# A change to a kernel

A Trainium2 kernel in raw Bass. Each change is traced through the code before it is run; then its result is given, and at the end why.

## The inputs

From the reference program:

~~~python
kernel_name = 'mk_xattn_seq_d2_seqx_r4_e4fad8'
~~~

The reference program's inputs, by name, type and shape:

~~~text
x: float32 [4, 512, 320]
ctx_2048: float32 [4, 512, 512]
fside_S_0: float32 [512]
L0_xattn_Wq: float32 [320, 320]
L0_xattn_Wk: float32 [320, 512]
L0_xattn_Wv: float32 [320, 512]
L0_xattn_Wk_ip: float32 [320, 512]
L0_xattn_Wv_ip: float32 [320, 512]
L0_xattn_Wo: float32 [320, 320]
L0_xattn_bo: float32 [320]
L1_xattn_W_q: float32 [320, 320]
L1_xattn_W_k: float32 [512, 320]
L1_xattn_W_v: float32 [512, 320]
L1_xattn_W_k_ip: float32 [512, 320]
L1_xattn_W_v_ip: float32 [512, 320]
L1_xattn_W_out: float32 [320, 320]
L1_xattn_b_out: float32 [320]
~~~

## The kernel

This version passes the check below. Parts that the changes do not touch are left out, as marked.

~~~python
from contextlib import ExitStack
import concourse.bass as bass
from concourse import mybir
ACT = mybir.ActivationFunctionType
ALU = mybir.AluOpType
AX = mybir.AxisListType
F32 = mybir.dt.float32
F32R = mybir.dt.float32r
P = 128
BATCH, S, C, E, T = 4, 512, 320, 512, 512
HEADS, D = 20, 16
PAIRS = HEADS // 2
TEXT0 = 77
IPN = 4
TEXT1 = T - IPN
SCALE = float(D) ** -0.5
SEM_SCALE = 0.5
EPS = 1e-12
SC = S // P
TB = T // P
EB = E // P
CB = [P, P, C - 2 * P]
CBN = len(CB)
PART = D
SCORE_ROWS = 3 * PART
SHIFT_ROW = 64
SHIFT_ROWS = 33
ALL_ROWS = SHIFT_ROW + SHIFT_ROWS
SLOT_LOADS = 6 * 16
V0W = 2 * (D + 1)
GA = T - P
GW = GA + D
GN = TEXT1 - P
# ... lines 34 to 58 stand in the diff
def build(nc, xT, ctxT, mask, wq0, wk0, wv0, wki0, wvi0, wo0, bo0, wq1, wk1, wv1, wki1, wvi1, wo1, bo1, outT):
    with ExitStack() as ctx:
        def sb(name, shape, dt=F32):
            return ctx.enter_context(nc.sbuf_tensor(name, shape, dt))
        def sem(name):
            return ctx.enter_context(nc.semaphore(name))
        scratch = {n: nc.dram_tensor(f"parts_{n}", [2, HEADS, D, S], F32, kind="Internal").ap()
                   for n in ("k0", "q0", "k1", "q1")}
        w_small = {n: sb(f"w_{n}", [P, CBN, C]) for n in ("q0", "o0", "q1", "o1")}
        w_big = {n: sb(f"w_{n}", [P, EB, C]) for n in ("k0", "v0", "ki0", "vi0", "k1", "v1", "ki1", "vi1")}
        bias_o = [sb(f"bias_o{l}", [P, CBN]) for l in range(2)]
        mask_sb = sb("mask_sb", [P, SC])
        ctx_sb = sb("ctx_sb", [P, EB, T])
        x_sb = sb("x_sb", [P, CBN, S])
        x1_sb = sb("x1_sb", [P, CBN, S])
        ident = sb("ident", [P, P])
        ident_r = sb("ident_r", [P, P], F32R)
        ones = sb("ones", [P, P])
        pick = sb("pick", [IPN, IPN, P])
        ip_rows = sb("ip_rows", [P, 1])
        v0_sb = sb("v0_sb", [P, TB, HEADS, V0W])
        v1_sb = sb("v1_sb", [P, TB, C])
# ... lines 81 to 86 stand in the diff
        k_slot = [[sb(f"k_slot{l}{p}", [ALL_ROWS, T], F32R) for p in range(2)] for l in range(2)]
        row_max = [[sb(f"row_max{l}{p}", [P, SC, SHIFT_ROWS], F32R) for p in range(2)] for l in range(2)]
        probsT = [sb(f"probsT{p}", [P, TB, S]) for p in range(2)]
        probs = [sb(f"probs{p}", [P, SC, S]) for p in range(2)]
        parts_q = sb("parts_q", [P, 2, CBN, S])
# ... lines 92 to 94 left out
        out_all = sb("out_all", [P, HEADS * SC * V0W])
        o0_all = out_all[:, :].rearrange("p (h c w) -> p h c w", h=HEADS, c=SC)
        o1_all = out_all[:, 0:HEADS * SC * OUT1].rearrange("p (h c w) -> p h c w", h=HEADS, c=SC)
        sz_all = sb("sz_all", [P, HEADS, SC, SZW])
# ... lines 99 to 104 stand in the diff
        ip_norm2 = sb("ip_norm2", [P, IPN])
        rip = sb("rip", [P, IPN])
        fused = sb("fused", [P, nd, IPN])
# ... lines 108 to 117 stand in the diff
        ps_b = ctx.enter_context(nc.psum_tensor("ps_b", [P, 512], F32))
        ps_m = ctx.enter_context(nc.psum_tensor("ps_m", [P, 512], F32))
        ring = [ps_s[:, 0, :], ps_s[:, 1, :], ps_t[:, 0, :], ps_t[:, 1, :]]
        weights_in = sem("weights_in")
        filled, built = sem("filled"), sem("built")
        ident_r_in = sem("ident_r_in")
        dve_consts_in = sem("dve_consts_in")
        ctx_in, x_in = sem("ctx_in"), sem("x_in")
        job_done = sem("job_done")
        freed = {"A": sem("freed_by_act"), "D": sem("freed_by_dve")}
        high_in = sem("high_in")
        ip_sq_in = sem("ip_sq_in")
        gram_copied = sem("gram_copied")
        stored = {n: sem(f"stored_{n}") for n in scratch}
        y_out = sem("y_out")
        passed = sem("passed")
        heads_ready = sem("heads_ready")
        chain = sem("chain")
        ask_root, root_in = sem("ask_root"), sem("root_in")
        ask_exp, exp_in = sem("ask_exp"), sem("exp_in")
        slots_in = [[sem(f"slots_in{l}{p}") for p in range(2)] for l in range(2)]
        s_half = [sem(f"s_half{l}") for l in range(2)]
        max_half = [sem(f"max_half{l}") for l in range(2)]
        maxT_done = [sem(f"maxT_done{l}") for l in range(2)]
# ... lines 142 to 147 stand in the diff
        p_chunk = sem("p_chunk")
        v_in = sem("v_in")
# ... lines 150 to 165 stand in the diff
            with eng.Fori(0, PAIRS - 1) as pair:
                step(b, 2 * pair, 0, True, True, True)
# ... lines 168 to 176 stand in the diff
            for n, src in (("q0", wq0), ("o0", wo0), ("q1", wq1), ("o1", wo1)):
                sp.dma_start(w_small[n][:, 0:2, :], src[0:2 * P, :].rearrange("(k p) n -> p k n", p=P)).then_inc(weights_in, 16)
                sp.dma_start(w_small[n][0:CB[2], 2, :], src[2 * P:C, :]).then_inc(weights_in, 16)
            for l, src in ((0, bo0), (1, bo1)):
                for m in range(CBN):
                    sp.dma_start(bias_o[l][0:CB[m], m:m + 1], src[m * P:m * P + CB[m], :]).then_inc(weights_in, 16)
            sp.dma_start(mask_sb[:, :], mask).then_inc(weights_in, 16)
            def store(b, name):
                for part in range(2):
                    dst = scratch[name][part, :, :, :].rearrange("h d s -> (h d) s")
                    sp.dma_start(dst[0:2 * P, :].rearrange("(k p) s -> p k s", p=P),
                                 parts[name][part][:, 0:2, :]).then_inc(stored[name], 16)
                    sp.dma_start(dst[2 * P:C, :], parts[name][part][0:CB[2], 2, :]).then_inc(stored[name], 16)
            def load_slots(b, l, n, par):
                qs, ks = scratch[f"q{l}"], scratch[f"k{l}"]
                sp.wait_ge(pt_half[l], 2 * (HEADS * b + n - 1) + CREDIT)
                for i, (qp, kp) in enumerate(((0, 0), (0, 1), (1, 0))):
                    rows = slice(PART * i, PART * i + PART)
                    sp.dma_start(q_slot[par][rows, :].bitcast(F32), qs[qp, n, :, :]).then_inc(slots_in[l][par], 16)
                    sp.dma_start(k_slot[l][par][rows, :].bitcast(F32), ks[kp, n, :, :]).then_inc(slots_in[l][par], 16)
            def load_all(b, l):
# ... lines 198 to 220 stand in the diff
            nc.gpsimd.memset(pick[:, :, :], 0.0).then_inc(filled, 1)
            nc.gpsimd.memset(ones[:, :], 1.0).then_inc(filled, 1)
            nc.gpsimd.memset(out_all[:, 0:1], 0.0).then_inc(out_moved, CREDIT)
            pool.wait_ge(filled, 3)
            nc.gpsimd.affine_select(out=ident[:, :], in_=ident[:, :], compare_op=ALU.not_equal, fill=1.0, base=0,
# ... lines 226 to 232 stand in the diff
                        pool.wait_ge(max_half[1], 2 * (g + 2) + half + 1 + CREDIT)
                        pool.sem_inc(passed, 1)
                        nc.gpsimd.tensor_scalar_mul(exp_bias[par][:, 2 * half:2 * half + 2],
                                                    row_max[1][par][:, 2 * half:2 * half + 2, 0].bitcast(F32), -SCALE)\
                            .then_inc(bias_in, 1)
                if use:
                    pool.wait_ge(z_done, SC * (g + 1) + CREDIT)
                    pool.sem_inc(passed, 1)
                    nc.gpsimd.tensor_copy(o1_all[:, n, :, 0:OUT1 - 2], head_out[par][:, :, 0:OUT1 - 2]).then_inc(out_moved, 1)
                if scores:
                    nc.gpsimd.tensor_copy(gram[par][:, :, GA:GW], v1_sb[:, :, :].rearrange("p t (h d) -> p t h d", d=D)[:, :, n + 2, :])\
                        .then_inc(v_in, 1)
# ... lines 245 to 251 stand in the diff
                    lo = P * max(i, 1) - P
                    last = nc.gpsimd.tensor_copy(gram[1][:, i, lo:GA], gram[0][:, i, lo:GA])
# ... lines 254 to 265 stand in the diff
                wait_job(act, b, name, m)
                nc.scalar.activation(parts[name][0][0:CB[m], m, :].bitcast(F32R), bank(name, m)[0:CB[m], :],
                                     ACT.Copy).then_inc(high_in, 1)
            def shift(b, l, n, par):
# ... lines 270 to 294 stand in the diff
                            act.wait_ge(bias_in, 2 * (g + 2) + c // 2 + 1)
                        act.wait_ge(z_done, SC * g + c + 1 + CREDIT) if use else None
# ... lines 297 to 346 stand in the diff
            nc.vector.memset(v0_sb[:, :, :, :], 0.0)
            nc.vector.memset(ip_rows[:, :], 1.0)
            nc.vector.memset(dump[:, 8:9], 0.0).then_inc(chain, 1)
# ... lines 350 to 358 left out
            nc.vector.memset(v0_sb[0:TEXT0, 0, :, 2 * D + 1:V0W], 0.0).then_inc(dve_consts_in, 1)
# ... lines 360 to 362 left out
            def link(b, ins):
                links[0] += 1
                ins.then_inc(chain, 1)
# ... lines 366 to 373 stand in the diff
                if scores:
                    for half in range(2):
                        cs = slice(2 * half, 2 * half + 2)
                        dve.wait_ge(s_half[0], 2 * (HEADS * b + n + 2) + half + 1)
# ... lines 378 to 383 stand in the diff
                    cs = slice(2 * half, 2 * half + 2)
                    if half == 0:
                        dve.wait_ge(sz_moved, g + 1) if use else None
                    dve.wait_ge(s_half[1], 2 * (g + 2) + half + 1)
                    nc.vector.tensor_copy(sz[par][:, cs, 0:IPN], ps_s[:, :, TEXT1:T])
                    nc.vector.tensor_reduce(out=row_max[1][par][:, cs, 0:1], in_=ps_s[:, :, 0:TEXT1], axis=AX.X,
                                            op=ALU.max).then_inc(max_half[1], 1)
# ... lines 391 to 399 left out
                for c in range(SC):
                    last = nc.vector.tensor_tensor_reduce(out=probs[par][:, c, 0:P], in0=ps_b[:, P * c:P * c + P], in1=probs[par][:, c, 0:P],
                                                          scale=1.0, scalar=0.0, op0=ALU.mult, op1=ALU.add,
                                                          accum_out=out[:, c, NB:NB + 1])
                last.then_inc(zb_done, 1)
                for c in range(SC):
                    dve.wait_ge(w_done, SC * g + c + 1)
                    nc.vector.tensor_copy(out[:, c, 0:IPN + D], ps_w[c % 2][:, GN:GW])
                    nc.vector.tensor_tensor_reduce(out=probs[par][:, c, P:TEXT1], in0=ps_w[c % 2][:, 0:GN], in1=probs[par][:, c, P:TEXT1],
                                                   scale=1.0, scalar=0.0, op0=ALU.mult, op1=ALU.add,
# ... lines 410 to 434 stand in the diff
                zr = stat[:, :, 0:2]
                link(b, nc.vector.reciprocal(zr, o0.rearrange("p n (a w) -> p n a w", a=2)[:, :, :, D]))
                nc.vector.tensor_tensor(wide[0], o0[:, :, 0:D], stat[:, :, 0:1].to_broadcast([P, nd, D]), ALU.mult)
                link(b, nc.vector.tensor_tensor(wide[1], o0[:, :, D + 1:2 * D + 1], stat[:, :, 1:2].to_broadcast([P, nd, D]), ALU.mult))
# ... lines 439 to 451 stand in the diff
                o1 = out_all[:, 0:nd * OUT1].rearrange("p (n w) -> p n w", w=OUT1)
                szf = sz_all[:, :, :, :].rearrange("p h c w -> p (h c) w")
                rz, n2, rn = stat[:, :, 2:3], stat[:, :, 3:4], stat[:, :, 4:5]
# ... lines 455 to 484 left out
                for i in range(IPN):
                    for c in range(SC):
                        last = nc.vector.tensor_tensor(w4[1][:, :, c, :], f4[:, :, c, i:i + 1].to_broadcast([P, HEADS, D]),
                                                       vr[:, i, :, :], ALU.mult)
# ... lines 489 to 503 stand in the diff
            pe.wait_ge(ident_r_in, 1)
            pe.wait_ge(dve_consts_in, 1)
            pe.wait_ge(weights_in, WEIGHTS)
            def mm(out, lhsT, rhs, start, stop):
# ... lines 508 to 517 stand in the diff
                for e in range(EB):
                    last = mm(out, lhs(e), rhs(e), e == 0, e == EB - 1)
                return last
            def over_c(out, w, m, src):
                for e in range(CBN):
                    last = mm(out, w[0:CB[e], e, m * P:m * P + CB[m]], src[0:CB[e], e, :], e == 0, e == CBN - 1)
                return last
            def head_scores(b, l, n, pair, par, half):
                g = HEADS * b + n
                if half == 0:
                    pe.wait_ge(slots_in[l][par], SLOT_LOADS * (PAIRS * b + pair + 2))
                if l == 0:
                    pe.wait_ge(max_half[0], 2 * (g + 2) + half + CREDIT)
                else:
                    pe.wait_ge(p_chunk, SC * (g + 2) + 2 * half + CREDIT)
                for i in range(2):
                    c = 2 * half + i
                    last = mm(ps_s[:, i, :], q_slot[par][0:SCORE_ROWS, P * c:P * c + P], k_slot[l][par][0:SCORE_ROWS, :], True, True)
                last.then_inc(s_half[l], 1)
# ... lines 537 to 541 left out
            def head_scoresT(b, l, n, par, half):
# ... lines 543 to 545 left out
                pe.wait_ge(pt_half[l], 2 * (g + 1) + half + CREDIT)
                for i in range(2):
                    t = 2 * half + i
                    last = mm(ps_t[:, i, :], k_slot[l][1 - par][:, P * t:P * t + P], q_slot[1 - par][:, :], True, True)
# ... lines 550 to 579 stand in the diff
                    pe.wait_ge(z_done, SC * g + c - 1 + CREDIT)
                    out = ps_w[c % 2]
                    for t in range(TB):
                        rows = P if t < TB - 1 else P - IPN
                        lo = P * max(t, 1) - P
                        last = mm(out[:, lo:GW], probsT[par][0:rows, t, P * c:P * c + P], gram[par][0:rows, t, lo:GW],
# ... lines 586 to 611 left out
            def run_pe_heads(step, b):
                step(b, -2, 0, False, False, True, -1)
                step(b, -1, 1, False, True, True, -1)
                with pe.Fori(0, PAIRS - 1) as pair:
                    step(b, 2 * pair, 0, True, True, True, pair)
# ... lines 617 to 651 stand in the diff
                    .then_inc(job_done, 1)
                wait_freed(pe, b, "vip", 0)
# ... lines 654 to 683 stand in the diff
    import numpy as np
    import concourse.bacc as bacc
    from concourse.bass_utils import run_bass_kernel_spmd
# ... lines 687 to 711 left out
    out = nc.dram_tensor("outT", [BATCH, C, S], F32, kind="ExternalOutput").ap()
# ... lines 713 to 715 left out
~~~

## The check

Each version is built for the chip and then run in the instruction-level simulator with its race detector on. The run must end, and the outputs must be finite and agree with the reference within bounds. A version can fail by a data race, a semaphore race, a deadlock, NaN or inf, wrong values, a read of memory that it has not written, or a refusal by the build. The simulator fills memory that was never written with NaN and refuses most reads of bytes that still belong to an earlier tile.

## Change 1, to the kernel above

~~~diff
--- before.py
+++ after.py
@@ -34,25 +34,32 @@
 OUT1 = 24
 A1, V1, NA, NB = 0, IPN, IPN + D, IPN + D + 1
 SZW = 8
+NEXT = (
+    [("v0t", 0, "A")]
+    + [("v0i", t, "A") for t in range(TB)]
+    + [("k0", m, "D") for m in range(CBN)]
+    + [("q0", m, "D") for m in range(CBN)]
+)
 JOBS = (
-    [("k0", m, "D") for m in range(CBN)]
-    + [("q0", m, "D") for m in range(CBN)]
-    + [("k1", m, "D") for m in range(CBN)]
-    + [("v0t", 0, "A")]
-    + [("v0i", t, "A") for t in range(TB)]
+    [("k1", m, "D") for m in range(CBN)]
     + [("g", i, "A") for i in range(TB)]
-    + [("v1", t, "D") for t in range(TB)]
-    + [("ipn", 0, "D"), ("vip", 0, "D")]
-    + [("vrep", n, "D") for n in range(IPN)]
     + [("tr0", m, "A") for m in range(CBN)]
     + [("x1", m, "D") for m in range(CBN)]
     + [("q1", m, "D") for m in range(CBN)]
+    + [("v1", t, "A") for t in range(TB)]
+    + [("ipn", 0, "D"), ("vip", 0, "D")]
+    + [("vrep", n, "D") for n in range(IPN)]
+    + NEXT
     + [("tr1", m, "A") for m in range(CBN)]
     + [("y", m, "D") for m in range(CBN)]
 )
 JOB = {(name, m): k for k, (name, m, _) in enumerate(JOBS)}
+FIRST_NEXT = JOB["v0t", 0]
 FREED_BY = [e for _, _, e in JOBS]
+BEFORE = {e: [x for _, _, x in NEXT].count(e) for e in "AD"}
 PER_B = {e: FREED_BY.count(e) for e in "AD"}
+HIGHS = ("k1", "q1", "k0", "q0")
+FIRST = "first"
 RING = 4
 WEIGHTS = 16 * (8 + 8 + 2 * CBN + 1)
 CREDIT = 8
@@ -81,6 +88,7 @@
         gram00 = sb("gram00", [P, P])
         gram = [sb(f"gram{p}", [P, TB, GW]) for p in range(2)]
         ip_sq = sb("ip_sq", [P, EB, IPN])
+        v0_slot = [sb(f"v0_slot{p}", [P, TB, V0W]) for p in range(2)]
         vip = sb("vip", [IPN, C])
         vip_rep = sb("vip_rep", [P, IPN, C])
         q_slot = [sb(f"q_slot{p}", [ALL_ROWS, S], F32R) for p in range(2)]
@@ -99,6 +107,7 @@
         dump = sb("dump", [P, 64])
         heads_out = sb("heads_out", [P, SC, C])
         heads_outT = sb("heads_outT", [P, CBN, S])
+        outT0 = [heads_outT[0:V0W, p, :] for p in range(2)]
         nd = HEADS * SC
         stat = sb("stat", [P, nd, 8])
         root = sb("root", [P, nd + IPN])
@@ -108,10 +117,9 @@
         wide = [probs[i][:, :, :].rearrange("p c s -> p (c s)")[:, 0:nd * D].rearrange("p (n d) -> p n d", d=D)
                 for i in range(2)]
         parts = {"k0": [probsT[0][:, 0:CBN, :], probsT[1][:, 0:CBN, :]],
-                 "k1": [probs[0][:, 0:CBN, :], probs[1][:, 0:CBN, :]],
+                 "k1": [probsT[0][:, 0:CBN, :], probsT[1][:, 0:CBN, :]],
                  "q0": [parts_q[:, 0, :, :], parts_q[:, 1, :, :]],
                  "q1": [parts_q[:, 0, :, :], parts_q[:, 1, :, :]]}
-        y_sb = parts_q[:, 1, :, :]
         ps_s = ctx.enter_context(nc.psum_tensor("ps_s", [P, 2, 512], F32))
         ps_t = ctx.enter_context(nc.psum_tensor("ps_t", [P, 2, 512], F32))
         ps_w = [ctx.enter_context(nc.psum_tensor(f"ps_w{i}", [P, 512], F32)) for i in range(2)]
@@ -142,6 +150,9 @@
         shift_in = [sem(f"shift_in{l}") for l in range(2)]
         st_half = [sem(f"st_half{l}") for l in range(2)]
         pt_half = [sem(f"pt_half{l}") for l in range(2)]
+        v0_in = sem("v0_in")
+        oT_done = sem("oT_done")
+        oT_moved = sem("oT_moved")
         o_done = sem("o_done")
         o_moved = sem("o_moved")
         bias_in = sem("bias_in")
@@ -150,16 +161,24 @@
         b_done, w_done = sem("b_done"), sem("w_done")
         zb_done, z_done = sem("zb_done"), sem("z_done")
         sz_moved, out_moved = sem("sz_moved"), sem("out_moved")
-        def jobs_before(engine, k):
-            return sum(1 for e in FREED_BY[:k] if e == engine)
+        def jobs_done(b, k):
+            return k - FIRST_NEXT if b is FIRST else len(JOBS) * b + len(NEXT) + k
+        def freed_value(b, e, k):
+            if b is FIRST:
+                return CREDIT + FREED_BY[FIRST_NEXT:k].count(e)
+            return PER_B[e] * b + BEFORE[e] + CREDIT + FREED_BY[:k].count(e)
         def wait_freed(eng, b, name, m):
             k = JOB[name, m]
             e = FREED_BY[k]
-            eng.wait_ge(freed[e], PER_B[e] * b + CREDIT + jobs_before(e, k) + 1)
+            eng.wait_ge(freed[e], freed_value(b, e, k + 1))
         def wait_job(eng, b, name, m):
-            eng.wait_ge(job_done, len(JOBS) * b + JOB[name, m] + 1)
+            eng.wait_ge(job_done, jobs_done(b, JOB[name, m] + 1))
         def bank(name, m):
             return ring[JOB[name, m] % RING]
+        def run_batches(eng, batch):
+            with eng.Fori(0, BATCH - 1) as b:
+                batch(b, True)
+            batch(BATCH - 1, False)
         def run_heads(eng, step, b):
             step(b, -2, 0, False, False, True)
             step(b, -1, 1, False, True, True)
@@ -168,9 +187,14 @@
                 step(b, 2 * pair + 1, 1, True, True, True)
             step(b, HEADS - 2, 0, True, True, False)
             step(b, HEADS - 1, 1, True, False, False)
+        def load_inputs(eng, batch):
+            eng.dma_start(ctx_sb[:, :, :], ctxT[batch, :, :].rearrange("(k p) t -> p k t", p=P)).then_inc(ctx_in, 16)
+            eng.dma_start(x_sb[:, 0:2, :], xT[batch, 0:2 * P, :].rearrange("(k p) s -> p k s", p=P)).then_inc(x_in, 16)
+            eng.dma_start(x_sb[0:CB[2], 2, :], xT[batch, 2 * P:C, :]).then_inc(x_in, 16)
         block = ctx.enter_context(nc.Block())
         @block.sync
         def _(sp):
+            load_inputs(sp, 0)
             for n, src in (("k0", wk0), ("ki0", wki0), ("v0", wv0), ("vi0", wvi0),
                            ("k1", wk1), ("ki1", wki1), ("v1", wv1), ("vi1", wvi1)):
                 sp.dma_start(w_big[n][:, :, :], src.rearrange("(k p) n -> p k n", p=P)).then_inc(weights_in, 16)
@@ -198,23 +222,19 @@
                 with sp.Fori(0, PAIRS) as pair:
                     load_slots(b, l, 2 * pair, 0)
                     load_slots(b, l, 2 * pair + 1, 1)
-            with sp.Fori(0, BATCH) as b:
-                sp.wait_ge(freed["D"], PER_B["D"] * b + CREDIT)
-                sp.dma_start(ctx_sb[:, :, :], ctxT[b, :, :].rearrange("(k p) t -> p k t", p=P)).then_inc(ctx_in, 16)
-                sp.dma_start(x_sb[:, 0:2, :], xT[b, 0:2 * P, :].rearrange("(k p) s -> p k s", p=P)).then_inc(x_in, 16)
-                sp.dma_start(x_sb[0:CB[2], 2, :], xT[b, 2 * P:C, :]).then_inc(x_in, 16)
-                for name in ("k0", "q0", "k1"):
+            def split_and_loaded(b, batch, l, names):
+                for name in names:
                     wait_freed(sp, b, name, CBN - 1)
                     store(b, name)
-                for name in ("k0", "q0", "k1"):
-                    sp.wait_ge(stored[name], 64 * (b + 1))
+                for name in names:
+                    sp.wait_ge(stored[name], 64 * (batch + 1))
                 sp.sem_inc(passed, 1)
-                load_all(b, 0)
-                wait_freed(sp, b, "q1", CBN - 1)
-                store(b, "q1")
-                sp.wait_ge(stored["q1"], 64 * (b + 1))
-                sp.sem_inc(passed, 1)
-                load_all(b, 1)
+                load_all(batch, l)
+            split_and_loaded(FIRST, 0, 0, ("k0", "q0"))
+            with sp.Fori(0, BATCH - 1) as b:
+                split_and_loaded(b, b, 1, ("k1", "q1"))
+                split_and_loaded(b, b + 1, 0, ("k0", "q0"))
+            split_and_loaded(BATCH - 1, BATCH - 1, 1, ("k1", "q1"))
         @block.gpsimd
         def _(pool):
             nc.gpsimd.memset(ident[:, :], 0.0).then_inc(filled, 1)
@@ -226,7 +246,12 @@
                                     pattern=[[-1, P]], channel_multiplier=1).then_inc(built, 1)
             nc.gpsimd.affine_select(out=pick[:, :, :], in_=pick[:, :, :], compare_op=ALU.not_equal, fill=1.0, base=0,
                                     pattern=[[-1, IPN], [0, P]], channel_multiplier=1).then_inc(built, 1)
-            def step(b, n, par, use, transposed, scores):
+            def step0(b, n, par, use, transposed, scores):
+                if scores:
+                    pool.wait_ge(oT_moved, HEADS * b + n + 1 + CREDIT) if use else None
+                    pool.sem_inc(passed, 1)
+                    nc.gpsimd.tensor_copy(v0_slot[par][:, :, :], v0_sb[:, :, n + 2, :]).then_inc(v0_in, 1)
+            def step1(b, n, par, use, transposed, scores):
                 g = HEADS * b + n
                 if scores:
                     for half in range(2):
@@ -245,7 +270,10 @@
                     pool.wait_ge(p_chunk, SC * (g + 3) + CREDIT)
                     pool.sem_inc(passed, 1)
                     nc.gpsimd.tensor_copy(sz_all[:, n + 2, :, 0:IPN + 1], sz[par][:, :, 0:IPN + 1]).then_inc(sz_moved, 1)
-            with pool.Fori(0, BATCH) as b:
+            wait_freed(pool, FIRST, "v0i", TB - 1)
+            pool.sem_inc(passed, 1)
+            def batch(b, ahead):
+                run_heads(pool, step0, b)
                 wait_freed(pool, b, "g", TB - 1)
                 pool.sem_inc(passed, 1)
                 for i in range(TB):
@@ -254,12 +282,16 @@
                 last.then_inc(gram_copied, 1)
                 wait_freed(pool, b, "v1", TB - 1)
                 pool.sem_inc(passed, 1)
-                run_heads(pool, step, b)
+                run_heads(pool, step1, b)
+                if ahead:
+                    wait_freed(pool, b, "v0i", TB - 1)
+                    pool.sem_inc(passed, 1)
+            run_batches(pool, batch)
         @block.scalar
         def _(act):
             act.wait_ge(built, 2)
             nc.scalar.activation(ident_r[:, :], ident[:, :], ACT.Copy).then_inc(ident_r_in, 1)
-            for i, s in enumerate((freed["A"], pt_half[0], pt_half[1], o_moved, p_chunk)):
+            for i, s in enumerate((freed["A"], pt_half[0], pt_half[1], oT_moved, p_chunk)):
                 nc.scalar.activation(dump[:, i:i + 1], ident[:, 0:1], ACT.Copy).then_inc(s, CREDIT)
             act.wait_ge(dve_consts_in, 1)
             def high(b, name, m):
@@ -270,25 +302,25 @@
                 act.wait_ge(maxT_done[l], HEADS * b + n + 2)
                 nc.scalar.activation(q_slot[1 - par][SHIFT_ROW:ALL_ROWS, :], ps_m[0:SHIFT_ROWS, :], ACT.Copy)\
                     .then_inc(shift_in[l], 1)
-            def expT(b, l, n, par):
-                g = HEADS * b + n
-                for half in range(2):
-                    act.wait_ge(st_half[l], 2 * (g + 1) + half + 1)
-                    nc.scalar.activation(probsT[1 - par][:, 2 * half:2 * half + 2, :], ps_t[:, :, :], ACT.Exp,
-                                         scale=SCALE).then_inc(pt_half[l], 1)
+            def expT(b, l, n, par, half):
+                act.wait_ge(st_half[l], 2 * (HEADS * b + n + 1) + half + 1)
+                nc.scalar.activation(probsT[1 - par][:, 2 * half:2 * half + 2, :], ps_t[:, :, :], ACT.Exp,
+                                     scale=SCALE).then_inc(pt_half[l], 1)
             def step0(b, n, par, use, transposed, scores):
                 if transposed:
                     shift(b, 0, n, par)
-                    expT(b, 0, n, par)
-                if use:
-                    act.wait_ge(o_done, HEADS * b + n + 1)
-                    nc.scalar.activation(o0_all[:, n, :, :], ps_w[par][:, 0:SC * V0W].rearrange("p (c w) -> p c w", c=SC),
-                                         ACT.Copy).then_inc(o_moved, 1)
+                    expT(b, 0, n, par, 0)
+                if use:
+                    act.wait_ge(oT_done, HEADS * b + n + 1)
+                    nc.scalar.activation(outT0[par], ps_w[par][0:V0W, :], ACT.Copy).then_inc(oT_moved, 1)
+                if transposed:
+                    expT(b, 0, n, par, 1)
             def step1(b, n, par, use, transposed, scores):
                 g = HEADS * b + n
                 if transposed:
                     shift(b, 1, n, par)
-                    expT(b, 1, n, par)
+                    expT(b, 1, n, par, 0)
+                    expT(b, 1, n, par, 1)
                 if scores:
                     for c in range(SC):
                         if c % 2 == 0:
@@ -297,50 +329,75 @@
                         nc.scalar.activation(probs[par][:, c, 0:TEXT1], ps_s[:, c % 2, 0:TEXT1], ACT.Exp,
                                              bias=exp_bias[par][:, c:c + 1], scale=SCALE,
                                              accum_out=sz[par][:, c, IPN:IPN + 1]).then_inc(p_chunk, 1)
-            with act.Fori(0, BATCH) as b:
-                for name in ("k0", "q0", "k1"):
-                    for m in range(CBN):
-                        high(b, name, m)
+            def v0_text(b):
                 wait_job(act, b, "v0t", 0)
                 nc.scalar.activation(v0_sb[0:TEXT0, 0, :, 0:D],
                                      bank("v0t", 0)[0:TEXT0, 0:C].rearrange("p (h d) -> p h d", d=D),
                                      ACT.Copy).then_inc(freed["A"], 1)
+            def v0_ip(b, t):
+                wait_job(act, b, "v0i", t)
+                nc.scalar.activation(v0_sb[:, t, :, D + 1:2 * D + 1],
+                                     bank("v0i", t)[:, 0:C].rearrange("p (h d) -> p h d", d=D),
+                                     ACT.Copy, scale=ip_rows[:, :] if t == 0 else 1.0).then_inc(freed["A"], 1)
+            def gram_rows(b, i):
+                wait_job(act, b, "g", i)
+                src = bank("g", i)
+                diag = P if i < TB - 1 else P - IPN
+                dst = gram00[:, :] if i == 0 else gram[0][:, i, P * (i - 1):P * (i - 1) + diag]
+                nc.scalar.activation(dst, src[:, 0:diag], ACT.Copy)
+                nc.scalar.activation(gram[0][:, i, P * i - P + diag:GA], src[:, diag:T - P * i], ACT.Copy, scale=2.0)\
+                    .then_inc(freed["A"], 1)
+            def move_transposed(b, name):
+                for m in range(CBN):
+                    wait_job(act, b, name, m)
+                    nc.scalar.activation(heads_outT[0:CB[m], m, :], bank(name, m)[0:CB[m], :], ACT.Copy).then_inc(freed["A"], 1)
+            def highs(b, name):
+                for m in range(CBN):
+                    high(b, name, m)
+            def batch(b, ahead):
+                run_heads(act, step0, b)
+                highs(b, "k1")
+                for i in range(TB):
+                    gram_rows(b, i)
+                move_transposed(b, "tr0")
+                highs(b, "q1")
                 for t in range(TB):
-                    wait_job(act, b, "v0i", t)
-                    nc.scalar.activation(v0_sb[:, t, :, D + 1:2 * D + 1],
-                                         bank("v0i", t)[:, 0:C].rearrange("p (h d) -> p h d", d=D),
-                                         ACT.Copy, scale=ip_rows[:, :] if t == 0 else 1.0).then_inc(freed["A"], 1)
-                for i in range(TB):
-                    wait_job(act, b, "g", i)
-                    src = bank("g", i)
-                    diag = P if i < TB - 1 else P - IPN
-                    dst = gram00[:, :] if i == 0 else gram[0][:, i, P * (i - 1):P * (i - 1) + diag]
-                    nc.scalar.activation(dst, src[:, 0:diag], ACT.Copy)
-                    nc.scalar.activation(gram[0][:, i, P * i - P + diag:GA], src[:, diag:T - P * i], ACT.Copy, scale=2.0)\
-                        .then_inc(freed["A"], 1)
-                run_heads(act, step0, b)
-                for m in range(CBN):
-                    wait_job(act, b, "tr0", m)
-                    nc.scalar.activation(heads_outT[0:CB[m], m, :], bank("tr0", m)[0:CB[m], :], ACT.Copy).then_inc(freed["A"], 1)
-                for m in range(CBN):
-                    high(b, "q1", m)
+                    wait_job(act, b, "v1", t)
+                    nc.scalar.activation(v1_sb[:, t, :], bank("v1", t)[:, 0:C], ACT.Copy).then_inc(freed["A"], 1)
+                if ahead:
+                    wait_freed(act, b, "vip", 0)
+                    load_inputs(act, b + 1)
                 run_heads(act, step1, b)
+                if ahead:
+                    v0_text(b)
                 act.wait_ge(ask_root, b + 1)
                 nc.scalar.activation(root[:, :], root[:, :], ACT.Sqrt).then_inc(root_in, 1)
+                if ahead:
+                    v0_ip(b, 0)
+                    v0_ip(b, 1)
                 act.wait_ge(ask_exp, b + 1)
                 nc.scalar.activation(fused[:, :, :], fused[:, :, :], ACT.Exp).then_inc(exp_in, 1)
-                for m in range(CBN):
-                    wait_job(act, b, "tr1", m)
-                    nc.scalar.activation(heads_outT[0:CB[m], m, :], bank("tr1", m)[0:CB[m], :], ACT.Copy).then_inc(freed["A"], 1)
+                if ahead:
+                    v0_ip(b, 2)
+                    v0_ip(b, 3)
+                    highs(b, "k0")
+                    highs(b, "q0")
+                move_transposed(b, "tr1")
                 for m in range(CBN):
                     wait_freed(act, b, "y", m)
-                    act.dma_start(outT[b, m * P:m * P + CB[m], :], y_sb[0:CB[m], m, :]).then_inc(y_out, 16)
+                    act.dma_start(outT[b, m * P:m * P + CB[m], :], x1_sb[0:CB[m], m, :]).then_inc(y_out, 16)
+            v0_text(FIRST)
+            for t in range(TB):
+                v0_ip(FIRST, t)
+            highs(FIRST, "k0")
+            highs(FIRST, "q0")
+            run_batches(act, batch)
             act.wait_ge(y_out, 16 * CBN * BATCH + 16)
         @block.vector
         def _(dve):
-            for i, s in enumerate((freed["D"], max_half[0], max_half[1], z_done, zb_done)):
+            for i, s in enumerate((freed["D"], max_half[0], max_half[1], z_done, zb_done, o_moved)):
                 nc.vector.memset(stat[:, i, 0:1], 0.0).then_inc(s, CREDIT)
-            nc.vector.memset(stat[:, 5, 0:1], 0.0).then_inc(y_out, 16)
+            nc.vector.memset(stat[:, 6, 0:1], 0.0).then_inc(y_out, 16)
             zero = [t[:, :] for t in q_slot + k_slot[0] + k_slot[1]] + [t[:, :, :] for t in row_max[0] + row_max[1]]
             for t in zero:
                 nc.vector.memset(t.bitcast(F32), 0.0)
@@ -366,8 +423,8 @@
                 dve.wait_ge(chain, CHAIN_B * b + links[0] + CHAIN0)
             def low(b, name, m):
                 wait_job(dve, b, name, m)
-                k = ["k0", "q0", "k1", "q1"].index(name) * CBN + m
-                dve.wait_ge(high_in, 4 * CBN * b + k + 1)
+                k = HIGHS.index(name) * CBN + m
+                dve.wait_ge(high_in, k - 2 * CBN + 1 if b is FIRST else 4 * CBN * b + 2 * CBN + k + 1)
                 nc.vector.tensor_tensor(parts[name][1][0:CB[m], m, :], bank(name, m)[0:CB[m], :],
                                         parts[name][0][0:CB[m], m, :], ALU.subtract).then_inc(freed["D"], 1)
             def step0(b, n, par, use, transposed, scores):
@@ -378,6 +435,10 @@
                         nc.vector.tensor_reduce(out=row_max[0][par][:, cs, 0:1], in_=ps_s[:, :, 0:TEXT0], axis=AX.X, op=ALU.max)
                         nc.vector.tensor_reduce(out=row_max[0][par][:, cs, SHIFT_ROWS - 1:SHIFT_ROWS], in_=ps_s[:, :, TEXT0:T],
                                                 axis=AX.X, op=ALU.max).then_inc(max_half[0], 1)
+                if use:
+                    dve.wait_ge(o_done, HEADS * b + n + 1)
+                    nc.vector.tensor_copy(o0_all[:, n, :, :], ps_b[:, 0:SC * V0W].rearrange("p (c w) -> p c w", c=SC))\
+                        .then_inc(o_moved, 1)
             def step1(b, n, par, use, transposed, scores):
                 g = HEADS * b + n
                 def maxima(half):
@@ -410,25 +471,11 @@
                                                    accum_out=out[:, c, NA:NA + 1]).then_inc(z_done, 1)
                     if scores and c in (1, 2):
                         maxima(c - 1)
-            with dve.Fori(0, BATCH) as b:
+            def lows(b, name):
+                for m in range(CBN):
+                    low(b, name, m)
+            def batch(b, ahead):
                 links[0] = 0
-                dve.wait_ge(y_out, 16 * CBN * b + 16)
-                for name in ("k0", "q0", "k1"):
-                    for m in range(CBN):
-                        low(b, name, m)
-                dve.wait_ge(ctx_in, 16 * b + 16)
-                nc.vector.tensor_tensor(ip_sq[:, :, :], ctx_sb[:, :, TEXT1:T], ctx_sb[:, :, TEXT1:T], ALU.mult)\
-                    .then_inc(ip_sq_in, 1)
-                for t in range(TB):
-                    wait_job(dve, b, "v1", t)
-                    nc.vector.tensor_copy(v1_sb[:, t, :], bank("v1", t)[:, 0:C]).then_inc(freed["D"], 1)
-                wait_job(dve, b, "ipn", 0)
-                nc.vector.tensor_copy(ip_norm2[:, :], bank("ipn", 0)[:, 0:IPN]).then_inc(freed["D"], 1)
-                wait_job(dve, b, "vip", 0)
-                nc.vector.tensor_copy(vip[:, :], bank("vip", 0)[0:IPN, 0:C]).then_inc(freed["D"], 1)
-                for i in range(IPN):
-                    wait_job(dve, b, "vrep", i)
-                    nc.vector.tensor_copy(vip_rep[:, i, :], bank("vrep", i)[:, 0:C]).then_inc(freed["D"], 1)
                 run_heads(dve, step0, b)
                 dve.wait_ge(o_moved, HEADS * (b + 1) + CREDIT)
                 o0 = out_all[:, :].rearrange("p (n w) -> p n w", w=V0W)
@@ -439,13 +486,24 @@
                 by_head = heads_out[:, :, :].rearrange("p c (h d) -> p h c d", d=D)
                 w4 = [w.rearrange("p (h c) d -> p h c d", c=SC) for w in wide]
                 nc.vector.tensor_tensor(by_head, w4[0], w4[1], ALU.add).then_inc(heads_ready, 1)
+                lows(b, "k1")
+                dve.wait_ge(ctx_in, 16 * b + 16)
+                nc.vector.tensor_tensor(ip_sq[:, :, :], ctx_sb[:, :, TEXT1:T], ctx_sb[:, :, TEXT1:T], ALU.mult)\
+                    .then_inc(ip_sq_in, 1)
+                dve.wait_ge(y_out, 16 * CBN * b + 16)
                 for m in range(CBN):
                     wait_job(dve, b, "x1", m)
                     nc.vector.scalar_tensor_tensor(out=x1_sb[0:CB[m], m, :], in0=bank("x1", m)[0:CB[m], :],
                                                    scalar=bias_o[0][0:CB[m], m:m + 1], in1=x_sb[0:CB[m], m, :],
                                                    op0=ALU.add, op1=ALU.add).then_inc(freed["D"], 1)
-                for m in range(CBN):
-                    low(b, "q1", m)
+                lows(b, "q1")
+                wait_job(dve, b, "ipn", 0)
+                nc.vector.tensor_copy(ip_norm2[:, :], bank("ipn", 0)[:, 0:IPN]).then_inc(freed["D"], 1)
+                wait_job(dve, b, "vip", 0)
+                nc.vector.tensor_copy(vip[:, :], bank("vip", 0)[0:IPN, 0:C]).then_inc(freed["D"], 1)
+                for i in range(IPN):
+                    wait_job(dve, b, "vrep", i)
+                    nc.vector.tensor_copy(vip_rep[:, i, :], bank("vrep", i)[:, 0:C]).then_inc(freed["D"], 1)
                 run_heads(dve, step1, b)
                 dve.wait_ge(out_moved, HEADS * (b + 1) + CREDIT)
                 dve.wait_ge(sz_moved, HEADS * (b + 1))
@@ -489,15 +547,22 @@
                     link(b, last)
                     if i < IPN - 1:
                         link(b, nc.vector.tensor_tensor(wide[0], wide[0], wide[1], ALU.add))
+                    if ahead and i > 0:
+                        low(b, "k0", i - 1)
                 nc.vector.tensor_tensor(by_head, w4[0], w4[1], ALU.add).then_inc(heads_ready, 1)
+                if ahead:
+                    lows(b, "q0")
                 for m in range(CBN):
                     wait_job(dve, b, "y", m)
-                    nc.vector.scalar_tensor_tensor(out=y_sb[0:CB[m], m, :], in0=bank("y", m)[0:CB[m], :],
+                    nc.vector.scalar_tensor_tensor(out=x1_sb[0:CB[m], m, :], in0=bank("y", m)[0:CB[m], :],
                                                    scalar=bias_o[1][0:CB[m], m:m + 1], in1=x1_sb[0:CB[m], m, :],
                                                    op0=ALU.add, op1=ALU.add).then_inc(freed["D"], 1)
                 assert links[0] <= CHAIN_B, links[0]
                 while links[0] < CHAIN_B:
                     link(b, nc.vector.memset(dump[:, 8:9], 0.0))
+            lows(FIRST, "k0")
+            lows(FIRST, "q0")
+            run_batches(dve, batch)
         @block.tensor
         def _(pe):
             pe.wait_ge(built, 2)
@@ -508,10 +573,10 @@
                 return nc.tensor.matmul(out, lhsT, rhs, start=start, stop=stop)
             def free_bank(b, name, m):
                 k = JOB[name, m]
-                if k < RING:
+                if b is not FIRST and k < RING:
                     for e in "AD":
-                        pe.wait_ge(freed[e], PER_B[e] * b + CREDIT)
-                else:
+                        pe.wait_ge(freed[e], freed_value(b, e, 0))
+                elif b is not FIRST or k - RING >= FIRST_NEXT:
                     wait_freed(pe, b, *JOBS[k - RING][0:2])
                 return bank(name, m)
             def over_e(out, lhs, rhs):
@@ -550,30 +615,37 @@
                 last.then_inc(st_half[l], 1)
             def step0(b, n, par, use, transposed, scores, pair):
                 g = HEADS * b + n
-                def out0(c):
-                    for t in range(TB):
-                        last = mm(ps_w[par][:, V0W * c:V0W * c + V0W], probsT[par][:, t, P * c:P * c + P], v0_sb[:, t, n, :],
-                                  t == 0, t == TB - 1)
-                    return last
+                def values(t):
+                    last = mm(ps_w[par][0:V0W, :], v0_slot[par][:, t, :], probsT[par][:, t, :], t == 0, t == TB - 1)
+                    if t == TB - 1:
+                        last.then_inc(oT_done, 1)
+                if use:
+                    pe.wait_ge(pt_half[0], 2 * (g + 1) + CREDIT)
+                    pe.wait_ge(oT_moved, g - 1 + CREDIT)
+                    pe.wait_ge(v0_in, g + 1)
+                    values(0)
                 if transposed:
                     head_maxT(b, 0, n, par)
                 if use:
-                    pe.wait_ge(pt_half[0], 2 * (g + 1) + CREDIT)
-                    pe.wait_ge(o_moved, g - 1 + CREDIT)
-                    out0(0)
-                    out0(1)
+                    values(1)
                 if transposed:
                     head_scoresT(b, 0, n, par, 0)
-                if use:
-                    out0(2)
+                if scores:
+                    head_scores(b, 0, n, pair, par, 0)
+                if use:
+                    values(2)
+                    values(3)
                 if transposed:
                     head_scoresT(b, 0, n, par, 1)
                 if scores:
-                    head_scores(b, 0, n, pair, par, 0)
-                if use:
-                    out0(3).then_inc(o_done, 1)
-                if scores:
                     head_scores(b, 0, n, pair, par, 1)
+                if use:
+                    pe.wait_ge(oT_moved, g + 1 + CREDIT)
+                    pe.wait_ge(o_moved, g + CREDIT)
+                    for c in range(SC):
+                        last = nc.tensor.transpose(ps_b[:, V0W * c:V0W * c + V0W], outT0[par][:, P * c:P * c + P],
+                                                   ident[0:V0W, 0:V0W])
+                    last.then_inc(o_done, 1)
             def step1(b, n, par, use, transposed, scores, pair):
                 g = HEADS * b + n
                 def gram_product(c):
@@ -617,35 +689,48 @@
                     step(b, 2 * pair + 1, 1, True, True, True, pair)
                 step(b, HEADS - 2, 0, True, True, False, PAIRS - 1)
                 step(b, HEADS - 1, 1, True, False, False, PAIRS - 1)
-            with pe.Fori(0, BATCH) as b:
-                pe.wait_ge(ctx_in, 16 * b + 16)
-                pe.wait_ge(x_in, 32 * b + 32)
-                for m in range(CBN):
-                    out, cols = free_bank(b, "k0", m), slice(m * P, m * P + CB[m])
-                    over_e(out[0:CB[m], 0:TEXT0], lambda e: w_big["k0"][:, e, cols], lambda e: ctx_sb[:, e, 0:TEXT0])
-                    over_e(out[0:CB[m], TEXT0:T], lambda e: w_big["ki0"][:, e, cols], lambda e: ctx_sb[:, e, TEXT0:T])\
+            def keys(b, name, split, text):
+                for m in range(CBN):
+                    out, cols = free_bank(b, name, m), slice(m * P, m * P + CB[m])
+                    over_e(out[0:CB[m], 0:text], lambda e: w_big[name][:, e, cols], lambda e: ctx_sb[:, e, 0:text])
+                    over_e(out[0:CB[m], text:T], lambda e: w_big[split][:, e, cols], lambda e: ctx_sb[:, e, text:T])\
                         .then_inc(job_done, 1)
-                for m in range(CBN):
-                    over_c(free_bank(b, "q0", m)[0:CB[m], :], w_small["q0"], m, x_sb).then_inc(job_done, 1)
-                for m in range(CBN):
-                    out, cols = free_bank(b, "k1", m), slice(m * P, m * P + CB[m])
-                    over_e(out[0:CB[m], 0:TEXT1], lambda e: w_big["k1"][:, e, cols], lambda e: ctx_sb[:, e, 0:TEXT1])
-                    over_e(out[0:CB[m], TEXT1:T], lambda e: w_big["ki1"][:, e, cols], lambda e: ctx_sb[:, e, TEXT1:T])\
-                        .then_inc(job_done, 1)
-                out = free_bank(b, "v0t", 0)
-                over_e(out[0:TEXT0, 0:C], lambda e: ctx_sb[:, e, 0:TEXT0], lambda e: w_big["v0"][:, e, :]).then_inc(job_done, 1)
+            def by_channels(b, name, w, src):
+                for m in range(CBN):
+                    over_c(free_bank(b, name, m)[0:CB[m], :], w_small[w], m, src).then_inc(job_done, 1)
+            def by_keys(b, name, w):
                 for t in range(TB):
-                    out = free_bank(b, "v0i", t)
-                    over_e(out[:, 0:C], lambda e: ctx_sb[:, e, P * t:P * t + P], lambda e: w_big["vi0"][:, e, :])\
-                        .then_inc(job_done, 1)
+                    over_e(free_bank(b, name, t)[:, 0:C], lambda e: ctx_sb[:, e, P * t:P * t + P],
+                           lambda e: w_big[w][:, e, :]).then_inc(job_done, 1)
+            def for_layer0(b, batch):
+                pe.wait_ge(ctx_in, 16 * batch + 16)
+                pe.wait_ge(x_in, 32 * batch + 32)
+                over_e(free_bank(b, "v0t", 0)[0:TEXT0, 0:C], lambda e: ctx_sb[:, e, 0:TEXT0],
+                       lambda e: w_big["v0"][:, e, :]).then_inc(job_done, 1)
+                by_keys(b, "v0i", "vi0")
+                keys(b, "k0", "ki0", TEXT0)
+                by_channels(b, "q0", "q0", x_sb)
+            def transposed_heads(b, name, l):
+                pe.wait_ge(heads_ready, 2 * b + l + 1)
+                for m in range(CBN):
+                    out = free_bank(b, name, m)
+                    pe.sem_inc(passed, 1)
+                    for c in range(SC):
+                        last = nc.tensor.transpose(out[0:CB[m], P * c:P * c + P], heads_out[:, c, P * m:P * m + CB[m]],
+                                                   ident[:, :])
+                    last.then_inc(job_done, 1)
+                wait_freed(pe, b, name, CBN - 1)
+            def batch(b, ahead):
+                run_pe_heads(step0, b)
+                keys(b, "k1", "ki1", TEXT1)
                 for i in range(TB):
-                    out = free_bank(b, "g", i)
-                    over_e(out[:, 0:T - P * i], lambda e: ctx_sb[:, e, P * i:P * i + P], lambda e: ctx_sb[:, e, P * i:T])\
-                        .then_inc(job_done, 1)
-                for t in range(TB):
-                    out = free_bank(b, "v1", t)
-                    over_e(out[:, 0:C], lambda e: ctx_sb[:, e, P * t:P * t + P], lambda e: w_big["v1"][:, e, :])\
-                        .then_inc(job_done, 1)
+                    over_e(free_bank(b, "g", i)[:, 0:T - P * i], lambda e: ctx_sb[:, e, P * i:P * i + P],
+                           lambda e: ctx_sb[:, e, P * i:T]).then_inc(job_done, 1)
+                transposed_heads(b, "tr0", 0)
+                by_channels(b, "x1", "o0", heads_outT)
+                wait_freed(pe, b, "x1", CBN - 1)
+                by_channels(b, "q1", "q1", x1_sb)
+                by_keys(b, "v1", "v1")
                 pe.wait_ge(ip_sq_in, b + 1)
                 over_e(free_bank(b, "ipn", 0)[:, 0:IPN], lambda e: ones[:, :], lambda e: ip_sq[:, e, :]).then_inc(job_done, 1)
                 over_e(free_bank(b, "vip", 0)[0:IPN, 0:C], lambda e: ctx_sb[:, e, TEXT1:T], lambda e: w_big["vi1"][:, e, :])\
@@ -654,30 +739,17 @@
                 for i in range(IPN):
                     mm(free_bank(b, "vrep", i)[:, 0:C], pick[:, i, :], vip[:, :], True, True).then_inc(job_done, 1)
                 wait_freed(pe, b, "vrep", IPN - 1)
-                run_pe_heads(step0, b)
-                def transposed_heads(name, l):
-                    pe.wait_ge(heads_ready, 2 * b + l + 1)
-                    for m in range(CBN):
-                        out = free_bank(b, name, m)
-                        pe.sem_inc(passed, 1)
-                        for c in range(SC):
-                            last = nc.tensor.transpose(out[0:CB[m], P * c:P * c + P], heads_out[:, c, P * m:P * m + CB[m]],
-                                                       ident[:, :])
-                        last.then_inc(job_done, 1)
-                transposed_heads("tr0", 0)
-                wait_freed(pe, b, "tr0", CBN - 1)
-                for m in range(CBN):
-                    over_c(free_bank(b, "x1", m)[0:CB[m], :], w_small["o0"], m, heads_outT).then_inc(job_done, 1)
-                wait_freed(pe, b, "x1", CBN - 1)
-                for m in range(CBN):
-                    over_c(free_bank(b, "q1", m)[0:CB[m], :], w_small["q1"], m, x1_sb).then_inc(job_done, 1)
-                wait_freed(pe, b, "q1", CBN - 1)
                 pe.wait_ge(gram_copied, b + 1)
                 run_pe_heads(step1, b)
-                transposed_heads("tr1", 1)
-                wait_freed(pe, b, "tr1", CBN - 1)
-                for m in range(CBN):
-                    over_c(free_bank(b, "y", m)[0:CB[m], :], w_small["o1"], m, heads_outT).then_inc(job_done, 1)
+                if ahead:
+                    for_layer0(b, b + 1)
+                transposed_heads(b, "tr1", 1)
+                by_channels(b, "y", "o1", heads_outT)
+                if ahead:
+                    wait_freed(pe, b, "y", CBN - 1)
+            for_layer0(FIRST, 0)
+            wait_freed(pe, FIRST, "q0", CBN - 1)
+            run_batches(pe, batch)
 def kernel(x, ctx_2048, fside_S_0, L0_xattn_Wq, L0_xattn_Wk, L0_xattn_Wv, L0_xattn_Wk_ip, L0_xattn_Wv_ip, L0_xattn_Wo,
            L0_xattn_bo, L1_xattn_W_q, L1_xattn_W_k, L1_xattn_W_v, L1_xattn_W_k_ip, L1_xattn_W_v_ip, L1_xattn_W_out,
            L1_xattn_b_out):
~~~

### Trace

1. Hunks in order.
 - Constants: `JOBS` is reordered and `NEXT` (v0t, v0i, k0, q0) goes in before `tr1`. `FIRST_NEXT`, `BEFORE`, `HIGHS` and `FIRST` are new.
 - Buffers: `v0_slot` is new, `outT0` is a view of `heads_outT`, k1 parts move from `probs` to `probsT`, and `y_sb` goes.
 - Semaphores: `v0_in`, `oT_done` and `oT_moved`.
 - Helpers: `jobs_done`, `freed_value`, `wait_freed`, `wait_job`, `run_batches`, `load_inputs`.
 - Sync: the first inputs load up front; `split_and_loaded` replaces the loop body.
 - GpSimd: `step0` copies one head of `v0_sb` into `v0_slot`; the old `step` becomes `step1`.
 - Scalar: `expT` per half, `outT0` moves, `batch(b, ahead)`, v1 copies, input loads for b+1, y stores from `x1_sb`.
 - Vector: o0 copy from `ps_b`, lows for k0/q0 at the end of a batch, y written in place in `x1_sb`.
 - Tensor: `free_bank` with FIRST, transposed value products into `ps_w[par]`, transposes into `ps_b`, `for_layer0`, `batch(b, ahead)`.

2. Job numbers: k1 0-2, g 3-6, tr0 7-9, x1 10-12, q1 13-15, v1 16-19, ipn 20, vip 21, vrep 22-25, v0t 26, v0i 27-30, k0 31-33, q0 34-36, tr1 37-39, y 40-42. `len(JOBS)` = 43, `len(NEXT)` = 11, `FIRST_NEXT` = 26. By engine, A has g 4 + tr0 3 + v1 4 + v0 5 + tr1 3 = 19. D has k1 3 + x1 3 + q1 3 + ipn/vip 2 + vrep 4 + k0/q0 6 + y 3 = 24. The sum is 43, and `BEFORE` is A 5, D 6.

3. Does the FIRST round count correctly? v0t waits `job_done` at `jobs_done(FIRST, 27)` = 27 - 26 = 1, and the last q0 waits for 11. The PE issues 11 jobs in `for_layer0(FIRST, 0)`. `free_bank` skips its wait while `k - RING < FIRST_NEXT`, so jobs 26-29 have none. Job 30 waits on job 26 at A = 8 + 1 = 9, which `v0_text(FIRST)` supplies. These counts agree.

4. Batch 0: k1 m = 0 waits `job_done` >= 0 + 11 + 1 = 12, and the PE's twelfth job is k1 0. `free_bank(0, "k1", 0)` wants A >= 5 + 8 and D >= 6 + 8, which the first round gives. In batches 0, 1 and 2 `ahead` is True and all 43 jobs run, so batch b starts at 11 + 43b. The middle trip b = 1 starts at 54, and its k1 0 waits for 43 + 11 + 1 = 55. That matches too.

5. Layer 0 heads: is there a wait cycle? PE `values(0)` for head n waits `pt_half[0]` at 2(g+1)+8, both halves. ACT made the second half in step n-1 after moving `outT0` of head n-1, and that needs `oT_done`, issued by PE before `head_scoresT(..., 1)`. PE then waits `oT_moved` at g+1+8 before the transposes, and ACT's move needs only `oT_done`. No cycle appears. For slots, GpSimd waits `oT_moved` at HEADS*b+n+1+8 before refilling `v0_slot[par]`, after the PE's last read of head n. `v0_in` g+1 covers the fill of head n, so the slot is written before it is read.

6. Memory reuse: k0 and k1 both use `probsT`. Writes of k1 highs wait on `job_done` of jobs issued after all layer 0 heads, and the Trainium skill's TensorE page says matmuls start and complete in program order. Layer 1 exponentials reach `probsT` only after `slots_in`, which SP loads after `stored` is complete. The early `load_inputs(act, b + 1)` follows `wait_freed(act, b, "vip", 0)`; k1, g, v1, the `ip_sq` product and vip have read `ctx_sb` by then, and x1's residual read of `x_sb` precedes it on the vector queue. `x1_sb` is protected by `dve.wait_ge(y_out, 16 * CBN * b + 16)`. The new slots add 2*4*34*4 = 1088 bytes a partition. The transposes use at most 136 columns of `ps_b`, inside one bank.

7. Last batch, b = 3, from `batch(BATCH - 1, False)`. Do the counts know that NEXT is skipped? Before it `job_done` = 11 + 129 = 140. The PE runs jobs 0-25, reaching 166. `if ahead: for_layer0(b, b + 1)` is not taken, so jobs 26-36 never issue. The next call is `transposed_heads(b, "tr1", 1)`.

8. There, `free_bank(3, "tr1", 0)` has k = 37, so it takes the branch `wait_freed(pe, b, *JOBS[k - RING][0:2])`, with JOBS[33] = k0, m = 2, engine D. The value is `PER_B * b + BEFORE + CREDIT + FREED_BY[:34].count("D")` = 72 + 6 + 8 + (3+3+3+2+4+3 = 18) = 104.
 Supply to `freed["D"]`: 8 initial, 6 from FIRST, 72 from three full batches, and in batch 3 only k1 3, x1 3, q1 3, ipn/vip 2, vrep 4 = 15. That is 101. The vector engine's `low(b, "k0", i - 1)` and `lows(b, "q0")` are under `if ahead`.

9. Can anything else raise it by 3? Only y's three releases on D remain, and `wait_job(dve, b, "y", m)` needs PE jobs that stand behind this wait. They would bring exactly 104, but too late. Left-out lines of the vector tail are unchanged by the diff and contain no release of the skipped jobs.

10. ACT is stuck on its own: `move_transposed(3, "tr1")` waits `job_done` >= 129 + 11 + 38 = 178. Even if every job of the last batch issued, the total would be 140 + 32 = 172. Neither `jobs_done` nor `freed_value` takes `ahead`, so nothing subtracts the 11 skipped jobs.

11. Before that point no unordered access was found: ring reuse by v0t..v0i2 after the layer 1 heads rests on vrep's releases plus the heads' exponentials, whose waits on `pt_half` in `step1` are partly in left-out lines. That remains only a possibility. The certain fault is the last batch: PE waits for 104 with 101 available, ACT for 178 with 166 issued, and the vector engine for y jobs. The forecast is a hang in the final batch.

Verdict before the run: it deadlocks (chance of passing: 4 in 100).

### Result

The version deadlocked.

~~~text
DeadlockException: Deadlock detected!
simulate(): machine quiescent with 14 timeline(s) still parked — deadlock:
  Core 0: PE waits for DVE, DVE waits for PE.
  The program has branches, so an instruction said to be still to come may never run.
  Core 0: PE is stuck at I-4029 (EventSemaphore, just before kernel.py:719): freed_by_dve (Sem109) is 101 and must be >= 104. DVE I-2489 (TensorScalarPtr, kernel.py:557) would add 1, but DVE is stuck at it; 2 more instructions would add to it.
  C
~~~

## Trying a fix

Steps 8 to 10 found it. The message's 101 and 104 are the supply and demand in step 8; PE stands at the wait before `tr1`, DVE at `y`. Both helpers count the 11 skipped `NEXT` jobs, so both need the last batch's true list. The message is cut.

~~~diff
--- before.py
+++ after.py
@@ -162,10 +162,14 @@
         zb_done, z_done = sem("zb_done"), sem("z_done")
         sz_moved, out_moved = sem("sz_moved"), sem("out_moved")
+        def issued(b, k):
+            if isinstance(b, int):
+                return FREED_BY[:min(k, FIRST_NEXT)] + FREED_BY[FIRST_NEXT + len(NEXT):k]
+            return FREED_BY[:k]
         def jobs_done(b, k):
-            return k - FIRST_NEXT if b is FIRST else len(JOBS) * b + len(NEXT) + k
+            return k - FIRST_NEXT if b is FIRST else len(JOBS) * b + len(NEXT) + len(issued(b, k))
         def freed_value(b, e, k):
             if b is FIRST:
                 return CREDIT + FREED_BY[FIRST_NEXT:k].count(e)
-            return PER_B[e] * b + BEFORE[e] + CREDIT + FREED_BY[:k].count(e)
+            return PER_B[e] * b + BEFORE[e] + CREDIT + issued(b, k).count(e)
         def wait_freed(eng, b, name, m):
             k = JOB[name, m]
~~~

Only the last batch passes an integer. Its first `tr1` now waits for 101 on D, and ACT for job 167, which PE issues next. The banks of `tr1` and `y` 0 rest on `heads_ready`, after the heads' reads, since no `NEXT` job fills them. The final A count is 84 on both sides. The risks are a loop index that is a plain integer, and a race or wrong values in the tail that the hang hid. Chance of passing: 83 in 100.

The patched version passed the check.

The run confirms that the last batch ends and agrees with the reference once both helpers drop its skipped jobs; a chip was not tried. The patch cures the fault. The look-ahead and its overlap stay, and the waits on skipped jobs 33 to 36 become D >= 101, already supplied before the heads. `free_bank` could skip those waits instead, but the targets for the `tr1` and `y` jobs themselves would still need the corrected counts. The helper split was not tested apart.

## Why change 1 failed

The deciding rule comes from the code: a `wait_ge` target must count only increments that the program issues, and none that can come only after that wait. Before the change each batch ran every job of `JOBS` inside one loop, so a multiple of the batch plus a prefix count was exact. The Trainium skill's page on debugging hangs lists unsatisfiable semaphore waits as a cause, so a chip would be expected to hang too. That was not run.

The trace in hindsight. Steps 7 and 8 decided it, and both hold. Step 9 leaned on left-out vector lines; the message's "2 more instructions would add to it" fits the two y releases behind the one at which DVE is stuck. Step 10's figures recount correctly, but the message as printed names only PE and DVE. The patched version keeps the lines of step 11's doubt about ring reuse after the layer 1 heads, and it passed the check.

To carry over. When a loop is software-pipelined and its last pass is peeled without the look-ahead work, recompute each cumulative semaphore target and each bank-reuse wait behind the skipped work for that pass, and compare it with the increments really issued.
